# A change to a kernel

A Trainium2 kernel in raw Bass. Each change is traced through the code before it is run; then its result is given, and at the end why.

## The inputs

From the reference program:

~~~python
kernel_name = 'mk_conv_seq_d4_conv_nchw512_r2_819ffb'
~~~

The reference program's inputs, by name, type and shape:

~~~text
x: float32 [64, 256, 14, 14]
L0_conv_bn1_g: float32 [256]
L0_conv_bn1_b: float32 [256]
L0_conv_bn1_m: float32 [256]
L0_conv_bn1_v: float32 [256]
L0_conv_w_qkv_dw: float32 [256, 1, 3, 3]
L0_conv_w_qkv_pw: float32 [768, 256]
L0_conv_rel_table: float32 [169, 4]
L0_conv_w_out_dw: float32 [256, 1, 3, 3]
L0_conv_w_out_pw: float32 [256, 256]
L0_conv_bn2_g: float32 [256]
L0_conv_bn2_b: float32 [256]
L0_conv_bn2_m: float32 [256]
L0_conv_bn2_v: float32 [256]
L0_conv_w_mlp: float32 [256, 256]
L1_conv_gn_w: float32 [256]
L1_conv_gn_b: float32 [256]
L1_conv_qkv_w: float32 [768, 256]
L1_conv_qkv_b: float32 [768]
L1_conv_proj_w: float32 [256, 256]
L1_conv_proj_b: float32 [256]
L2_conv_norm_w: float32 [256]
L2_conv_norm_b: float32 [256]
L2_conv_qkv_w: float32 [768, 256]
L2_conv_qkv_b: float32 [768]
L2_conv_proj_w: float32 [256, 256]
L2_conv_proj_b: float32 [256]
L3_conv_gamma: float32 [256]
L3_conv_beta: float32 [256]
L3_conv_wq: float32 [256, 256]
L3_conv_bq: float32 [256]
L3_conv_wk: float32 [256, 256]
L3_conv_bk: float32 [256]
L3_conv_wv: float32 [256, 256]
L3_conv_bv: float32 [256]
L3_conv_wo: float32 [256, 256]
L3_conv_bo: float32 [256]
~~~

## The kernel

This version passes the check below. Parts that the changes do not touch are left out, as marked.

~~~python
import numpy as np
import concourse.bass as bass
from concourse import mybir
from contextlib import ExitStack
F32 = mybir.dt.float32
F32R = mybir.dt.float32r
I32 = mybir.dt.int32
ACT = mybir.ActivationFunctionType
ALU = mybir.AluOpType
AX = mybir.AxisListType
IMAGES, CH, SIDE = 64, 256, 14
TOK = SIDE * SIDE
HALF = TOK // 2
PAIRS = IMAGES // 2
KC = CH // 128
N2 = 2 * TOK
# ... lines 17 to 39 left out
GN1 = (35, 36, 37, 38)
L1_KV, L1_Q, L1_CTX, L1_OUT = (39, 40, 41, 42), (43, 44), (45, 46), (47, 48)
GN2 = (48, 49, 50, 51)
# ... lines 43 to 46 left out
UNITS = 2 * H2
L2_RDEN, L2_RT, L2_REP, L2_PROJ = ATT + UNITS, 73, (74, 75), (76, 77)
GN3 = (77, 78, 79, 80)
# ... lines 50 to 53 left out
W_SHAPES = {
    "bn_g": (128, 4), "bn_b": (128, 4), "bn_m": (128, 4), "bn_v": (128, 4),
    "dw1": (128, KC, 9), "frac": (128, 6),
# ... lines 57 to 63 stand in the diff
    "heads": (H2, KC, 128), "eye": (128, 128),
    "gn3_w": (128, 4), "gn3_b": (128, 4), "q3": (128, KC, CH), "k3": (128, KC, CH), "v3": (128, KC, CH),
# ... lines 66 to 72 stand in the diff
        def sb(name, shape, dt=F32):
            return ctx.enter_context(nc.sbuf_tensor(name, shape, dt))
        def sem(name):
            return ctx.enter_context(nc.semaphore(name))
        class Count:
            def __init__(self, name, per):
                self.sem, self.per = sem(name), per
            def at(self, p, k):
                return p * self.per + k
        class Bank:
# ... lines 83 to 88 stand in the diff
                self.filled, self.emptied = Count(name + "_filled", fills), Count(name + "_emptied", reads)
            def full(self, p, use):
                fills, _, f, _ = self.before[use]
                return self.filled.at(p, fills + f)
            def free(self, p, use):
                return self.emptied.at(p, self.before[use][1])
            def read(self, p, use):
                _, reads, _, r = self.before[use]
                return self.emptied.at(p, reads + r)
        def psum(name):
# ... lines 99 to 117 stand in the diff
        y1 = sb("y1", [128, KC, 2 * PAD, SIDE])
        rs_d = sb("rs_d", [128, 2 * SIDE, 6])
# ... lines 120 to 131 left out
        opad = sb("opad", [128, 2, 2 * PAD, PAD])
        y2 = sb("y2", [128, KC, 2 * PAD, SIDE])
# ... lines 134 to 139 stand in the diff
        rk = sb("rk", [HALF, 4])
        mq = sb("mq", [128, KC, 2])
# ... lines 142 to 145 left out
        rq = sb("rq", [128, KC, 2])
        cx = sb("cx", [128, 2, KC, CH])
# ... lines 148 to 153 stand in the diff
        nm2 = sb("nm2", [HALF, 2, 2])
        e2 = sb("e2", [HALF, 2, 2, TOK])
        den2 = sb("den2", [HALF, 4, H2])
        pt2 = sb("pt2", [HALF, 2, 2, TOK])
        a2 = sb("a2", [128, 2, KC, TOK])
        rden2 = sb("rden2", [HALF, 4, H2])
# ... lines 160 to 165 stand in the diff
        m3 = sb("m3", [HALF, 4])
        t3 = sb("t3", [HALF, 4])
# ... lines 168 to 174 left out
        class GroupNorm:
            def __init__(self, n):
# ... lines 177 to 179 left out
                self.group = sb(f"gn{n}_group", [128, 2, 4])
                self.v = sb(f"gn{n}_v", [128, 4])
                self.half = sb(f"gn{n}_half", [128, 4])
                self.y = sb(f"gn{n}_y", [128, 4])
                self.t = sb(f"gn{n}_t", [128, 4])
                self.scale = sb(f"gn{n}_scale", [128, 4])
                self.shift = sb(f"gn{n}_shift", [128, 4])
                self.stat_steps = Count(f"gn{n}_stat_steps", 9)
# ... lines 188 to 193 stand in the diff
        ps_b = psum("ps_b")
        bank_a = Bank("l0_attention", psum("ps_a"), [
            *uses("q0", "q1", "k"), *uses("v", reads=2), *uses("s0", "s1", "t0", "t1"), *uses("o0", "o1", reads=2)])
        bank_b = Bank("l0_tail", ps_b, uses("pw0", "pw1", "mlp0", "mlp1", "gn"))
        bank_n = Bank("l2_tail", ps_b, uses("rt", "rep0", "rep1", "proj0", "proj1", "gn"))
        bank_c = Bank("l1_main", psum("ps_c"), [
            *uses("kv0", "kv1", "kv2", "kv3"), *uses("q0", "q1", "ctx0", "ctx1", reads=2), *uses("out0", "out1")])
        bank_d = Bank("l2_head", psum("ps_d"), uses("gn", "q0", "k0", "v0", "q1", "k1", "v1"))
        bank_e = Bank("l3_main", psum("ps_e"), [
            *uses("v0", "v1", "v2", "v3", "q0", "q1"), *uses("s0", "s1", reads=2), *uses("t0", "t1"),
            *uses("o0", "o1", reads=2)])
        bank_s = Bank("l2_scores", psum("ps_s"), uses(*range(UNITS), reads=2))
        bank_t = Bank("l2_turned", psum("ps_t"), uses(*range(UNITS)))
        bank_o = Bank("l2_heads_out", psum("ps_o"), [(0, H2, 1), (1, H2, 1)])
        weights_in = sem("weights_in")
# ... lines 209 to 215 stand in the diff
        conv1_steps = Count("conv1_steps", KC * 9)
        resize_steps = Count("resize_steps", KC * 9)
        l0_soft_steps = Count("l0_soft_steps", 2 * 4)
        l0_exp_done = Count("l0_exp_done", 2)
        l0_probs = Count("l0_probs", 2)
        conv2_steps = Count("conv2_steps", KC * 9)
        act0_done = Count("act0_done", KC)
        k_less = Count("k_less", 4)
        k_exp_done = Count("k_exp_done", 4)
        k_rsum = Count("k_rsum", 4)
        k_scaled = Count("k_scaled", 4)
        q_less_steps = Count("q_less_steps", KC * 3)
        q_rsum = Count("q_rsum", KC)
        hop_done, out_ready = Count("hop_done", 16), Count("out_ready", 16)
        max2_done = Count("max2_done", UNITS)
        rden_done = Count("rden_done", 1)
        l3_less_steps = Count("l3_less_steps", 2 * 5)
        l3_rsum = Count("l3_rsum", 2)
# ... lines 234 to 239 stand in the diff
            with eng.Fori(LAST_LAG + 1, PAIRS - 1) as t:
                step(t)
            for t in range(PAIRS - 1, PAIRS + LAST_LAG):
                step(t)
        def pair_of(t, u, start):
            if start % SLOTS != u:
                return None
            p = t - start // SLOTS
            return p if not isinstance(t, int) or 0 <= p < PAIRS else None
        def linker(eng, count, p, k):
            done = [k]
            def link(ins):
                done[0] += 1
                ins.then_inc(count.sem, 1)
                eng.wait_ge(count.sem, count.at(p, done[0]))
# ... lines 255 to 259 left out
        def of_tile(i, tc):
            return slice(i * TOK + tc * HALF, i * TOK + (tc + 1) * HALF)
        def of_chunk(m):
            return slice(128 * m, 128 * (m + 1))
# ... lines 264 to 266 left out
            return tile[:, c].rearrange("p (i r) n -> p i r n", i=2)[:, :, 1:SIDE + 1, 1:SIDE + 1]
        def window(tile, c, k):
# ... lines 269 to 279 stand in the diff
                dst = w[name][:]
                if name in W_PARTS:
                    dst = dst[..., 0:W_PARTS[name]]
                sp.dma_start(dst, a[name]).then_inc(weights_in, 16)
            sp.wait_ge(weights_in, WEIGHTS)
            def alone():
                sp.sem_inc(sp_held, 1)
            def step(t):
                for u in range(SLOTS):
# ... lines 289 to 295 left out
                    if p is not None:
                        sp.wait_ge(bank_b.emptied.sem, bank_b.free(p, "pw0"))
# ... lines 298 to 301 left out
                    if p is not None:
                        sp.wait_ge(bank_c.emptied.sem, bank_c.read(p, "out1"))
# ... lines 304 to 316 left out
                    if p is not None:
                        sp.wait_ge(bank_e.emptied.sem, bank_e.read(p, "o1"))
# ... lines 319 to 321 left out
            run(sp, step)
            sp.wait_ge(stored.sem, stored.at(PAIRS, 0))
# ... lines 324 to 333 stand in the diff
                link = linker(pool, resize_steps, p, 9 * c)
                pool.wait_ge(conv1_steps.sem, conv1_steps.at(p, KC * 8 + c + 1))
# ... lines 336 to 338 left out
                frac_x = w["frac"][:].unsqueeze(1).broadcast_to([128, 2 * SIDE, 6])
                frac_y = w["frac"][:].unsqueeze(1).unsqueeze(3).broadcast_to([128, 2, 6, R7])
# ... lines 341 to 349 left out
                first = yr[:, c, :, 0, 0:T7].rearrange("p i (a b) -> p i a b", a=R7)
# ... lines 351 to 355 left out
            def normalized(p, n, bank, src, dst):
# ... lines 357 to 359 left out
                pool.wait_ge(bank.emptied.sem, bank.read(p, "gn"))
# ... lines 361 to 378 left out
                for c in range(KC):
                    for i in range(2):
                        j = 2 * c + i
                        alone()
                        g.tensor_scalar(dst[:, c, of_image(i)], src[:, c, of_image(i)], t.scale[:, j:j + 1],
                                        t.shift[:, j:j + 1], ALU.mult, ALU.add).then_inc(t.done.sem, 1)
            def step(t):
                for u in range(SLOTS):
                    for i in range(2):
                        p = pair_of(t, u, L0_SUM[i])
                        if p is not None:
                            pool.wait_ge(l0_soft_steps.sem, l0_soft_steps.at(p, 4 * (i + 1)))
                            pool.wait_ge(bank_a.emptied.sem, bank_a.free(p, "q0"))
# ... lines 392 to 407 left out
                    p = pair_of(t, u, GN1[2])
                    if p is not None:
                        pool.wait_ge(bank_c.emptied.sem, bank_c.free(p, "kv0"))
# ... lines 411 to 417 stand in the diff
                        pool.wait_ge(bank_e.emptied.sem, bank_e.free(p, "v0"))
                        normalized(p, 3, bank_n, x3, xn3)
# ... lines 420 to 423 left out
            run(pool, step)
        @block.scalar
# ... lines 426 to 434 stand in the diff
                        p = pair_of(t, u, ATT + n + 1)
                        if p is not None:
                            act.wait_ge(bank_t.filled.sem, bank_t.full(p, n))
                            act.wait_ge(bank_o.filled.sem, bank_o.filled.at(p, max(n - 1, 0)))
                            s.copy(turned(n), bank_t.t[0:HALF, 0:N2]).then_inc(bank_t.emptied.sem, 1)
                    for n in range(UNITS):
                        p = pair_of(t, u, ATT + n)
                        if p is not None:
# ... lines 443 to 448 left out
                            for tc in range(2):
                                s.activation(e2[:, n % 2, tc], bank_s.t[0:HALF, of_image(tc)], ACT.Exp,
                                             bias=nm2[:, n % 2, tc:tc + 1], accum_out=den2[:, 2 * i + tc, h:h + 1]
                                             ).then_inc(bank_s.emptied.sem, 1)
                    for i in range(2):
                        p = pair_of(t, u, ATT + H2 * (i + 1) + 1)
                        if p is not None:
                            act.wait_ge(bank_o.filled.sem, bank_o.full(p, i))
                            act.wait_ge(bank_n.emptied.sem, bank_n.free(p, "rt"))
                            s.copy(a2[:, i].rearrange("p c n -> p (c n)"), bank_o.t[:, 0:N2]).then_inc(bank_o.emptied.sem, 1)
# ... lines 459 to 477 left out
                    if p is not None:
                        act.wait_ge(bank_a.filled.sem, bank_a.full(p, "v"))
                        src = bank_a.t[:].rearrange("p (i m d) -> p i m d", i=2, m=2)
# ... lines 481 to 539 left out
                    for i in range(2):
                        p = pair_of(t, u, L2_V[i])
                        if p is not None:
                            act.wait_ge(bank_d.filled.sem, bank_d.full(p, f"v{i}"))
                            s.copy(v2[:, i].rearrange("p c n -> p (c n)"), bank_d.t[0:HALF, :]).then_inc(bank_d.emptied.sem, 1)
                    for j in range(4):
                        p = pair_of(t, u, L3_V[j])
                        if p is not None:
                            act.wait_ge(bank_e.filled.sem, bank_e.full(p, f"v{j}"))
                            s.copy(v3t[:, j], bank_e.t[0:HALF, 0:CH + 1]).then_inc(bank_e.emptied.sem, 1)
                    for c in range(KC):
                        p = pair_of(t, u, L3_Q[c])
                        if p is not None:
                            act.wait_ge(bank_e.filled.sem, bank_e.full(p, f"q{c}"))
                            s.activation(qt3[:, c], bank_e.t[:, 0:N2], ACT.Identity, bias=qu3[:, c:c + 1]
                                         ).then_inc(bank_e.emptied.sem, 1)
                    for i in range(2):
                        p = pair_of(t, u, L3_S[i])
                        if p is not None:
                            act.wait_ge(l3_less_steps.sem, l3_less_steps.at(p, 5 * (i + 1)))
                            for tc in range(2):
                                j = 2 * i + tc
                                s.activation(e3[:, j], bank_e.t[0:HALF, of_image(tc)], ACT.Exp, scale=SCALE3,
                                             bias=nm3[:, j:j + 1], accum_out=s3[:, j:j + 1]
                                             ).then_inc(bank_e.emptied.sem, 1)
                        p = pair_of(t, u, L3_T[i])
                        if p is not None:
# ... lines 567 to 572 stand in the diff
            v = nc.vector
            def rsqrt(link, x, half, y, tmp):
                link(v.tensor_scalar(half, x, -0.5, None, ALU.mult))
                link(v.tensor_scalar(y.bitcast(I32), x.bitcast(I32), -0.5, MAGIC, ALU.mult, ALU.add))
# ... lines 577 to 580 left out
            dve.wait_ge(weights_in, WEIGHTS)
            bn_done = [0]
            def bn_link(ins):
                bn_done[0] += 1
                ins.then_inc(bn_steps, 1)
                dve.wait_ge(bn_steps, bn_done[0])
            bn_link(v.tensor_scalar(bn_v[:], w["bn_v"][:], EPS, None, ALU.add))
            rsqrt(bn_link, bn_v[:], bn_half[:], bn_y[:], bn_t[:])
            bn_link(v.tensor_tensor(bn_scale[:], bn_y[:], w["bn_g"][:], ALU.mult))
            bn_link(v.tensor_tensor(bn_t[:], bn_scale[:], w["bn_m"][:], ALU.mult))
# ... lines 591 to 613 stand in the diff
                dve.wait_ge(bank.filled.sem, bank.filled.at(p, 0))
                for j in range(4):
                    v.bn_stats(t.stats[:, j], src[:, j // 2, of_image(j % 2)]).then_inc(t.stat_steps.sem, 1)
# ... lines 617 to 622 left out
                v.tensor_tensor(t.mine[:, 1], t.mine[:, 1], t.sq[:], ALU.add).then_inc(t.stats_ready.sem, 1)
            def group_means(p, n, bank):
                t = gn[n]
                dve.wait_ge(bank.filled.sem, bank.full(p, "gn"))
                dve.wait_ge(t.steps.sem, t.steps.at(p, 0))
                v.tensor_copy(t.group[:], bank.t[:, 0:8].rearrange("p (a b) -> p a b", a=2)).then_inc(bank.emptied.sem, 1)
            def step(t):
                for u in range(SLOTS):
                    for n in range(UNITS):
                        p = pair_of(t, u, ATT + n)
                        if p is not None:
                            dve.wait_ge(bank_s.filled.sem, bank_s.full(p, n))
# ... lines 635 to 663 left out
                    for k in range(9):
                        p = pair_of(t, u, CONV1[k])
                        if p is not None:
                            for c in range(KC):
                                dst, tap = y1[:, c, 0:CR], w["dw1"][:, c, k:k + 1]
# ... lines 669 to 671 left out
                                        dve.wait_ge(bank_a.emptied.sem, bank_a.read(p - 1, "q1"))
# ... lines 673 to 678 left out
                    for k in range(9):
                        p = pair_of(t, u, CONV2[k])
                        if p is not None:
                            for c in range(KC):
                                dst, tap = y2[:, c, 0:CR], w["dw2"][:, c, k:k + 1]
# ... lines 684 to 732 left out
                            link(v.tensor_scalar(mqb[:, c], mq[:, c], w["qb1"][:, c:c + 1], -1.0, ALU.add, ALU.mult))
                            v.tensor_scalar(bq_less[:, c], mqb[:, c], w["qb1"][:, c:c + 1], None, ALU.add
                                            ).then_inc(q_less_steps.sem, 1)
# ... lines 736 to 789 left out
                    for i in range(2):
                        p = pair_of(t, u, L3_S[i])
                        if p is not None:
                            both = slice(2 * i, 2 * i + 2)
                            dve.wait_ge(bank_e.filled.sem, bank_e.full(p, f"s{i}"))
# ... lines 795 to 802 left out
                        if p is not None:
                            dve.wait_ge(bank_e.emptied.sem, bank_e.read(p, f"s{i}"))
                            dve.wait_ge(p3_done.sem, p3_done.at(p, 0))
                            v.reciprocal(r3[:, 2 * i:2 * i + 2], s3[:, 2 * i:2 * i + 2]).then_inc(l3_rsum.sem, 1)
                    for i in range(2):
                        p = pair_of(t, u, L3_O[i])
                        if p is not None:
                            dve.wait_ge(bank_e.filled.sem, bank_e.full(p, f"o{i}"))
                            dve.wait_ge(out_ready.sem, out_ready.at(p, 16))
                            for m in range(KC):
# ... lines 813 to 818 stand in the diff
            def mm(dst, lhsT, rhs, start, stop):
                return nc.tensor.matmul(dst, lhsT, rhs, start=start, stop=stop)
# ... lines 821 to 826 stand in the diff
            for m in range(KC):
                last = product(bank_a.t[:, m * CH:(m + 1) * CH], lambda k: w["v1"][:, k, of_chunk(m)], lambda k: w["p1"][:, k])
            last.then_inc(fold_filled, 1)
            product(ps_b[0:HALF, 0:CH], lambda k: w["vb1_rep"][:, k], lambda k: w["p1"][:, k]).then_inc(fold_filled, 1)
            for m in range(KC):
                last = product(bank_c.t[:, m * CH:(m + 1) * CH], lambda k: w["q3"][:, k, of_chunk(m)], lambda k: w["k3"][:, k])
# ... lines 833 to 846 stand in the diff
                pe.wait_ge(bank_s.emptied.sem, bank_s.free(p, n))
                if n == 0:
                    pe.wait_ge(bank_d.emptied.sem, bank_d.read(p, "k0"))
                if n == 4:
                    pe.wait_ge(bank_d.emptied.sem, bank_d.read(p, "k1"))
                for tc in range(2):
                    last = mm(bank_s.t[0:HALF, of_image(tc)], q2[r:r + 32, c, of_tile(i, tc)],
                              k2[r:r + 32, c, of_image(i)], True, True)
                last.then_inc(bank_s.filled.sem, 1)
            def turn2(p, n):
                pe.wait_ge(bank_t.emptied.sem, bank_t.free(p, n))
                pe.wait_ge(bank_s.emptied.sem, bank_s.read(p, n))
                for tc in range(2):
                    for sc in range(2):
                        last = nc.tensor.transpose(bank_t.t[0:HALF, of_tile(sc, tc)],
                                                   e2[:, n % 2, tc, sc * HALF:(sc + 1) * HALF], eye[0:HALF, 0:HALF])
                last.then_inc(bank_t.filled.sem, 1)
            def values2(p, n):
                i, h = n // H2, n % H2
                c, r = h // 4, 32 * (h % 4)
                if h == 0:
                    pe.wait_ge(bank_o.emptied.sem, bank_o.free(p, i))
                    pe.wait_ge(bank_d.emptied.sem, bank_d.read(p, f"v{i}"))
# ... lines 870 to 872 left out
            def step(t):
                for u in range(SLOTS):
# ... lines 875 to 891 left out
                    if p is not None:
                        pe.wait_ge(bank_a.emptied.sem, bank_a.free(p, "k"))
                        pe.wait_ge(resize_steps.sem, resize_steps.at(p, 9 * KC))
                        for m in range(2):
                            last = product(bank_a.t[:, 2 * T7 * m:2 * T7 * (m + 1)], lambda k: w["k0"][:, k, of_chunk(m)],
# ... lines 897 to 899 left out
                    if p is not None:
                        pe.wait_ge(bank_a.emptied.sem, bank_a.free(p, "v"))
                        for i in range(2):
                            last = product(bank_a.t[:, i * CH:(i + 1) * CH],
                                           lambda k: yr[:, k, i].rearrange("p a n -> p (a n)"), lambda k: w["v0"][:, k])
                        last.then_inc(bank_a.filled.sem, 1)
                    for i in range(2):
                        p = pair_of(t, u, L0_S[i])
                        if p is not None:
                            pe.wait_ge(bank_a.emptied.sem, bank_a.free(p, f"s{i}"))
                            r = 64 * i
                            for j in range(8):
                                image, tc, m = j // 4, j // 2 % 2, j % 2
                                last = mm(bank_a.t[0:HALF, j * T7:(j + 1) * T7], q0[r:r + 64, m, of_tile(image, tc)],
# ... lines 914 to 916 left out
                        if p is not None:
                            pe.wait_ge(bank_a.emptied.sem, bank_a.free(p, f"t{i}"))
                            pe.wait_ge(l0_probs.sem, l0_probs.at(p, 2))
                            for tc in range(2):
                                for m in range(2):
                                    last = nc.tensor.transpose(bank_a.t[:, of_tile(m, tc)],
# ... lines 923 to 926 left out
                        if p is not None:
                            pe.wait_ge(bank_a.emptied.sem, bank_a.free(p, f"o{i}"))
                            for m in range(2):
                                last = mm(bank_a.t[:, of_image(m)], v0[:, i, m], pt0[:, i, m], True, True)
                            last.then_inc(bank_a.filled.sem, 1)
                    for c in range(KC):
                        p = pair_of(t, u, L0_PW[c])
                        if p is not None:
                            if c == 0 and not (isinstance(p, int) and p < 3):
                                pe.wait_ge(bank_n.emptied.sem, bank_n.free(p - 2, "rt"))
                            pe.wait_ge(bank_b.emptied.sem, bank_b.free(p, f"pw{c}"))
# ... lines 938 to 942 left out
                        if p is not None:
                            pe.wait_ge(bank_b.emptied.sem, bank_b.free(p, f"mlp{c}"))
# ... lines 945 to 947 left out
                    for n, stage, bank, group in ((1, GN1, bank_b, "group32"), (2, GN2, bank_d, "group8"),
                                                  (3, GN3, bank_n, "group8")):
                        p = pair_of(t, u, stage[1])
                        if p is not None:
                            pe.wait_ge(bank.emptied.sem, bank.free(p, "gn"))
                            pe.wait_ge(gn[n].stats_ready.sem, gn[n].stats_ready.at(p, 1))
                            mm(bank.t[:, 0:8], w[group][:], gn[n].mine[:].rearrange("p a b -> p (a b)"), True, True
                               ).then_inc(bank.filled.sem, 1)
                    for j in range(4):
# ... lines 957 to 971 stand in the diff
                            pe.wait_ge(bank_c.emptied.sem, bank_c.free(p, f"ctx{i}"))
                            pe.wait_ge(k_scaled.sem, k_scaled.at(p, 2 * (i + 1)))
                            for c in range(KC):
                                last = product(bank_c.t[:, c * CH:(c + 1) * CH], lambda k: kv[:, 2 * i + k, of_chunk(c)],
                                               lambda k: kv[:, 2 * i + k, CH:2 * CH])
                            last.then_inc(bank_c.filled.sem, 1)
                    for c in range(KC):
                        p = pair_of(t, u, L1_OUT[c])
                        if p is not None:
                            pe.wait_ge(bank_c.emptied.sem, bank_c.free(p, f"out{c}"))
                            for i in range(2):
                                last = product(bank_c.t[:, of_image(i)], lambda k: cx[:, i, k, of_chunk(c)],
                                               lambda k: qe[:, k, of_image(i)])
                            last.then_inc(bank_c.filled.sem, 1)
                    for c in range(KC):
                        for name, start in zip(("q", "k"), L2_QK[c]):
# ... lines 988 to 1003 stand in the diff
                        if p is not None:
                            values2(p, n)
                    p = pair_of(t, u, L2_RT)
                    if p is not None:
                        pe.wait_ge(bank_b.emptied.sem, bank_b.free(min(p + 3, PAIRS) if isinstance(p, int) else p + 3, "pw0"))
                        pe.wait_ge(bank_n.emptied.sem, bank_n.free(p, "rt"))
                        pe.wait_ge(rden_done.sem, rden_done.at(p, 1))
                        for j in range(4):
                            last = nc.tensor.transpose(bank_n.t[0:H2, j * HALF:(j + 1) * HALF], rden2[:, j],
                                                       eye[0:HALF, 0:HALF])
                        last.then_inc(bank_n.filled.sem, 1)
                    for i in range(2):
                        p = pair_of(t, u, L2_REP[i])
                        if p is not None:
                            pe.wait_ge(bank_n.emptied.sem, bank_n.free(p, f"rep{i}"))
                            for c in range(KC):
                                last = mm(bank_n.t[:, of_image(c)], w["heads"][:, c], rt2[:, of_image(i)], True, True)
                            last.then_inc(bank_n.filled.sem, 1)
                    for c in range(KC):
                        p = pair_of(t, u, L2_PROJ[c])
                        if p is not None:
                            pe.wait_ge(bank_n.emptied.sem, bank_n.free(p, f"proj{c}"))
                            product(bank_n.t[:, 0:N2], lambda k: w["p2"][:, k, of_chunk(c)], lambda k: a2[:, :, k]
                                    ).then_inc(bank_n.filled.sem, 1)
                    for j in range(4):
# ... lines 1029 to 1043 stand in the diff
                            pe.wait_ge(bank_e.emptied.sem, bank_e.free(p, f"s{i}"))
                            for tc in range(2):
                                last = product(bank_e.t[0:HALF, of_image(tc)], lambda k: qt3[:, k, of_tile(i, tc)],
                                               lambda k: xn3[:, k, of_image(i)])
                            last.then_inc(bank_e.filled.sem, 1)
                        p = pair_of(t, u, L3_T[i])
                        if p is not None:
                            pe.wait_ge(bank_e.emptied.sem, bank_e.free(p, f"t{i}"))
                            pe.wait_ge(p3_done.sem, p3_done.at(p, 2 * (i + 1)))
                            for tc in range(2):
                                for sc in range(2):
                                    last = nc.tensor.transpose(bank_e.t[0:HALF, of_tile(sc, tc)],
                                                               e3[:, 2 * i + tc, sc * HALF:(sc + 1) * HALF],
                                                               eye[0:HALF, 0:HALF])
                            last.then_inc(bank_e.filled.sem, 1)
                        p = pair_of(t, u, L3_O[i])
                        if p is not None:
                            pe.wait_ge(bank_e.emptied.sem, bank_e.free(p, f"o{i}"))
                            for m in range(KC):
                                last = product(bank_e.t[:, of_image(m)], lambda k: v3t[:, 2 * i + k, of_chunk(m)],
                                               lambda k: pt3[:, i, k])
                            last.then_inc(bank_e.filled.sem, 1)
            run(pe, step)
def rows(x):
    return np.ascontiguousarray(np.moveaxis(x.reshape(KC, 128, *x.shape[1:]), 0, 1))
def laid_out(v):
    z = {}
    both = lambda a, b: np.concatenate([rows(a), rows(b)], axis=1)
# ... lines 1072 to 1077 left out
    at = np.linspace(0.0, SIDE - 1, R7, dtype=np.float32)[:6]
# ... lines 1079 to 1089 left out
    at = (r[:, None] - kr[None] + R7 - 1) * side + (c[:, None] - kc[None] + R7 - 1)
    z["bias0"] = table[at].reshape(2, HALF, T7, 2, 2).transpose(1, 4, 0, 3, 2).reshape(HALF, 2, 4, T7)
    for n, size in ((32, 32), (8, 8)):
        z[f"group{n}"] = np.kron(np.eye(128 // size), np.full((size, size), 1.0 / size)).astype(np.float32)
# ... lines 1094 to 1100 stand in the diff
    z["gn2_w"], z["gn2_b"] = twice(v["L2_conv_norm_w"]), twice(v["L2_conv_norm_b"])
    q, k, u = v["L2_conv_qkv_w"].reshape(H2, 3, D2, CH).transpose(1, 0, 2, 3).reshape(3, CH, CH)
    qb, kb, ub = v["L2_conv_qkv_b"].reshape(H2, 3, D2).transpose(1, 0, 2).reshape(3, CH)
    z["q2"], z["k2"], z["v2"] = rows(q.T), rows(k.T), rows(u.T)
    z["qb2"], z["kb2"], z["vb2"] = rows(qb), rows(kb), rows(ub)
    z["p2"], z["pb2"] = rows(v["L2_conv_proj_w"].T), rows(v["L2_conv_proj_b"])
# ... lines 1107 to 1125 left out
~~~

## The check

Each version is built for the chip and then run in the instruction-level simulator with its race detector on. The run must end, and the outputs must be finite and agree with the reference within bounds. A version can fail by a data race, a semaphore race, a deadlock, NaN or inf, wrong values, a read of memory that it has not written, or a refusal by the build. The simulator fills memory that was never written with NaN and refuses most reads of bytes that still belong to an earlier tile.

## Change 1, to the kernel above

~~~diff
--- before.py
+++ after.py
@@ -57,7 +57,7 @@
     "q0": (128, KC, CH), "k0": (128, KC, CH), "v0": (128, KC, CH), "bias0": (HALF, 2, 4, T7),
     "dw2": (128, KC, 9), "o0": (128, KC, CH), "mlp0": (128, KC, CH),
     "gn1_w": (128, 4), "gn1_b": (128, 4), "group32": (128, 128), "group8": (128, 128),
-    "q1": (128, KC, CH), "qb1": (128, KC), "kv1": (128, KC, 2 * CH), "kvb1": (HALF, 2 * CH),
+    "q1": (128, KC, CH), "qb1": (128, KC), "k1": (128, KC, CH), "kvb1": (HALF, 2 * CH),
     "v1": (128, KC, CH), "vb1_rep": (128, KC, HALF), "p1": (128, KC, CH), "pb1": (128, KC),
     "gn2_w": (128, 4), "gn2_b": (128, 4), "q2": (128, KC, CH), "k2": (128, KC, CH), "v2": (128, KC, CH),
     "qb2": (128, KC), "kb2": (128, KC), "vb2": (128, KC), "p2": (128, KC, CH), "pb2": (128, KC),
@@ -66,7 +66,9 @@
     "o3": (128, KC, CH), "qb3": (128, KC), "kb3": (128, KC), "vb3": (128, KC), "ob3": (128, KC),
     "qb3_rep": (128, KC, HALF),
 }
-W_PARTS = {"kv1": CH, "kvb1": CH}
+W_PARTS = {"kvb1": CH}
+W_EARLY = ("k1", "q1", "v1", "vb1_rep", "p1", "q2", "k2", "v2", "vb2", "q3", "k3", "v3", "o3", "vb3", "qb3_rep")
+SPLIT = {"kv1": 2 * CH, "q1": CH, "q2": CH, "k2": CH, "v2": CH, "v3": CH + 2, "q3": CH}
 def build(nc, a):
     ctx = ExitStack()
     with ctx:
@@ -83,6 +85,7 @@
             def __init__(self, name, tensor, uses):
                 self.t = tensor
                 self.before, fills, reads = {}, 0, 0
+                self.first = uses[0][0]
                 for use, f, r in uses:
                     self.before[use] = (fills, reads, f, r)
                     fills, reads = fills + f, reads + r
@@ -99,19 +102,22 @@
             return ctx.enter_context(nc.psum_tensor(name, [128, 512], F32))
         w = {}
         for name, shape in W_SHAPES.items():
-            w[name] = sb("w_" + name, list(shape))
+            if name not in W_EARLY:
+                w[name] = sb("w_" + name, list(shape))
+        ws = {name: sb(f"ws_{name}", [128, 2, KC, columns], F32R) for name, columns in SPLIT.items()}
         bn_scale, bn_shift = sb("bn_scale", [128, 4]), sb("bn_shift", [128, 4])
         bn_v, bn_half = sb("bn_v", [128, 4]), sb("bn_half", [128, 4])
         bn_y, bn_t = sb("bn_y", [128, 4]), sb("bn_t", [128, 4])
-        kv1, kvb1 = w["kv1"], w["kvb1"]
+        kvb1 = w["kvb1"]
         qb2s = sb("qb2s", [128, KC])
         pb2 = sb("pb2", [128, KC])
-        q3 = sb("q3", [128, KC, CH])
-        v3 = sb("v3", [128, KC, CH + 1])
         qu3 = sb("qu3", [128, KC])
         ob3 = sb("ob3", [128, KC])
         bqk3 = sb("bqk3", [HALF, 1])
         x_in = sb("x_in", [128, KC, N2])
+        with ExitStack() as early:
+            for name in W_EARLY:
+                w[name] = early.enter_context(nc.sbuf_tensor("w_" + name, list(W_SHAPES[name]), F32))
         x_res = sb("x_res", [128, KC, N2])
         xpad = sb("xpad", [128, KC, 2 * PAD, PAD])
         CR = 2 * PAD - 2
@@ -134,6 +140,7 @@
         act0 = sb("act0", [128, KC, N2])
         x1 = sb("x1", [128, KC, N2])
         xn1 = sb("xn1", [128, KC, N2])
+        xs1 = sb("xs1", [128, 2, KC, N2], F32R)
         kv = sb("kv", [HALF, 4, 2 * CH])
         nmk = sb("nmk", [HALF, 4])
         sk = sb("sk", [HALF, 4])
@@ -148,6 +155,7 @@
         x2 = sb("x2", [128, KC, N2])
         x2b = sb("x2b", [128, KC, N2])
         xn2 = sb("xn2", [128, KC, N2])
+        xs2 = sb("xs2", [128, 2, KC, N2], F32R)
         q2 = sb("q2", [128, KC, N2])
         k2 = sb("k2", [128, KC, N2])
         v2 = sb("v2", [HALF, 2, 2, CH])
@@ -160,6 +168,7 @@
         rt2 = sb("rt2", [H2, 2 * TOK])
         x3 = sb("x3", [128, KC, N2])
         xn3 = sb("xn3", [128, KC, N2])
+        xs3 = sb("xs3", [128, 2, KC, N2], F32R)
         v3t = sb("v3t", [HALF, 4, CH + 1])
         rb3 = sb("rb3", [HALF, 4])
         qt3 = sb("qt3", [128, KC, N2])
@@ -188,6 +197,8 @@
                 self.stats_ready = Count(f"gn{n}_stats_ready", 1)
                 self.steps = Count(f"gn{n}_steps", 5 + 4 * NEWTON + 3)
                 self.done = Count(f"gn{n}_done", 4)
+                self.high = Count(f"gn{n}_high", KC)
+                self.low = Count(f"gn{n}_low", KC)
         gn = {1: GroupNorm(1), 2: GroupNorm(2), 3: GroupNorm(3)}
         def uses(*names, reads=1):
             return [(name, 1, reads) for name in names]
@@ -209,7 +220,8 @@
         consts_set = sem("consts_set")
         sp_held, pool_held, dve_held = sem("sp_held"), sem("pool_held"), sem("dve_held")
         bn_steps = sem("bn_steps")
-        fold_filled, fold_emptied = sem("fold_filled"), sem("fold_emptied")
+        fold_filled = sem("fold_filled")
+        early_high, early_steps = sem("early_high"), sem("early_steps")
         x_loaded = Count("x_loaded", 16)
         res_loaded = Count("res_loaded", 16)
         bn1_done = Count("bn1_done", KC)
@@ -234,6 +246,7 @@
         p3_done = Count("p3_done", 4)
         stored = Count("stored", 16)
         block = ctx.enter_context(nc.Block())
+        splits = ((1, GN1, bank_c, xn1, xs1), (2, GN2, bank_d, xn2, xs2), (3, GN3, bank_e, xn3, xs3))
         def run(eng, step):
             for t in range(-1, LAST_LAG + 1):
                 step(t)
@@ -269,11 +282,27 @@
             return tile[:, c, k // 3:k // 3 + CR, k % 3:k % 3 + SIDE]
         def turned(n):
             return pt2[:, n % 2].rearrange("p c n -> p (c n)")
+        def of_fold(k):
+            return slice(k * CH, (k + 1) * CH)
+        def early_sources():
+            def parts(name, k, src, at=0):
+                columns = slice(at, at + src.shape[-1])
+                return ws[name][:, 0, k, columns], ws[name][:, 1, k, columns], src
+            for k in range(KC):
+                yield parts("kv1", k, w["k1"][:, k])
+                for name in ("q1", "q2", "k2", "v2"):
+                    yield parts(name, k, w[name][:, k])
+            for k in range(KC):
+                yield parts("kv1", k, bank_a.t[:, of_fold(k)], CH)
+                yield parts("q3", k, bank_c.t[:, of_fold(k)])
+                yield parts("v3", k, (bank_d, bank_e)[k].t[:, 0:CH + 2])
         WEIGHTS = 16 * len(W_SHAPES)
         CONSTS = 5
         BN_STEPS = 3 + 3 * NEWTON + 3 + 1
         FOLDS = 6
-        FOLD_COPIES = 11
+        PLAIN = KC * 5
+        FOLDED = KC * 3
+        EARLY_STEPS = PLAIN + FOLDED + 5
         @block.sync
         def _(sp):
             for name in W_SHAPES:
@@ -324,10 +353,10 @@
         @block.gpsimd
         def _(pool):
             g = nc.gpsimd
+            pool.wait_ge(early_steps, EARLY_STEPS)
             for tile in (xpad, opad, yr, p0, v0):
                 g.memset(tile[:], 0.0).then_inc(consts_set, 1)
             pool.wait_ge(consts_set, CONSTS)
-            pool.wait_ge(weights_in, WEIGHTS)
             def alone():
                 pool.sem_inc(pool_held, 1)
             def resize(p, c):
@@ -411,7 +440,7 @@
                         normalized(p, 1, bank_b, x1, xn1)
                     p = pair_of(t, u, GN2[2])
                     if p is not None:
-                        pool.wait_ge(bank_d.emptied.sem, bank_d.free(p, "gn"))
+                        pool.wait_ge(gn[2].low.sem, gn[2].low.at(p, 0))
                         normalized(p, 2, bank_d, x2, xn2)
                     p = pair_of(t, u, GN3[2])
                     if p is not None:
@@ -426,9 +455,13 @@
         def _(act):
             s = nc.scalar
             act.wait_ge(weights_in, WEIGHTS)
+            for n, (high, low, src) in enumerate(early_sources()):
+                if n == PLAIN:
+                    act.wait_ge(fold_filled, FOLDS)
+                s.copy(high, src).then_inc(early_high, 1)
+            act.wait_ge(early_steps, EARLY_STEPS)
             act.wait_ge(bn_steps, BN_STEPS)
             act.wait_ge(consts_set, CONSTS)
-            act.wait_ge(fold_emptied, FOLD_COPIES)
             def step(t):
                 for u in range(SLOTS):
                     for n in range(1, UNITS, 2):
@@ -567,6 +600,13 @@
                             act.wait_ge(bank_e.filled.sem, bank_e.full(p, f"t{i}"))
                             s.copy(pt3[:, i].rearrange("p c n -> p (c n)"), bank_e.t[0:HALF, 0:N2]
                                    ).then_inc(bank_e.emptied.sem, 1)
+                    for n, stage, bank, src, dst in splits:
+                        p = pair_of(t, u, stage[3])
+                        if p is not None:
+                            act.wait_ge(bank.emptied.sem, bank.free(p, bank.first))
+                            for c in range(KC):
+                                act.wait_ge(gn[n].done.sem, gn[n].done.at(p, 2 * (c + 1)))
+                                s.copy(dst[:, 0, c], src[:, c]).then_inc(gn[n].high.sem, 1)
             run(act, step)
         @block.vector
         def _(dve):
@@ -591,23 +631,16 @@
             bn_link(v.tensor_tensor(bn_shift[:], w["bn_b"][:], bn_t[:], ALU.subtract))
             bn_link(v.tensor_scalar(qb2s[:], w["qb2"][:], SCALE2, None, ALU.mult))
             assert bn_done[0] == BN_STEPS
+            for n, (high, low, src) in enumerate(early_sources()):
+                dve.wait_ge(early_high, n + 1 if n < PLAIN else PLAIN + FOLDED)
+                v.tensor_tensor(low, src, high, ALU.subtract).then_inc(early_steps, 1)
             dve.wait_ge(fold_filled, FOLDS)
-            folded = [
-                v.tensor_copy(kv1[:, 0, CH:2 * CH], bank_a.t[:, 0:CH]),
-                v.tensor_copy(kv1[:, 1, CH:2 * CH], bank_a.t[:, CH:2 * CH]),
-                v.tensor_copy(kvb1[:, CH:2 * CH], ps_b[0:HALF, 0:CH]),
-                v.tensor_copy(q3[:, 0], bank_c.t[:, 0:CH]),
-                v.tensor_copy(q3[:, 1], bank_c.t[:, CH:2 * CH]),
-                v.tensor_copy(v3[:, 0], bank_d.t[:, 0:CH + 1]),
-                v.tensor_copy(v3[:, 1], bank_e.t[:, 0:CH + 1]),
-                v.tensor_tensor(pb2[:], bank_s.t[:, 0:KC], w["pb2"][:], ALU.add),
-                v.tensor_copy(qu3[:], bank_s.t[:, 2:2 + KC]),
-                v.tensor_tensor(ob3[:], bank_s.t[:, 4:4 + KC], w["ob3"][:], ALU.add),
-                v.tensor_copy(bqk3[:], bank_s.t[0:HALF, 6:7]),
-            ]
-            for ins in folded:
-                ins.then_inc(fold_emptied, 1)
-            dve.wait_ge(fold_emptied, FOLD_COPIES)
+            v.tensor_copy(kvb1[:, CH:2 * CH], ps_b[0:HALF, 0:CH]).then_inc(early_steps, 1)
+            v.tensor_tensor(pb2[:], bank_s.t[:, 0:KC], w["pb2"][:], ALU.add).then_inc(early_steps, 1)
+            v.tensor_copy(qu3[:], bank_s.t[:, 2:2 + KC]).then_inc(early_steps, 1)
+            v.tensor_tensor(ob3[:], bank_s.t[:, 4:4 + KC], w["ob3"][:], ALU.add).then_inc(early_steps, 1)
+            v.tensor_copy(bqk3[:], bank_s.t[0:HALF, 6:7]).then_inc(early_steps, 1)
+            dve.wait_ge(early_steps, EARLY_STEPS)
             def group_stats(p, n, src, bank):
                 t = gn[n]
                 link = linker(dve, t.stat_steps, p, 8)
@@ -813,6 +846,12 @@
                                 v.scalar_tensor_tensor(out=out[:, m, of_image(i)], in0=bank_e.t[:, of_image(m)],
                                                        scalar=ob3[:, m:m + 1], in1=out[:, m, of_image(i)],
                                                        op0=ALU.add, op1=ALU.add).then_inc(bank_e.emptied.sem, 1)
+                    for n, stage, bank, src, dst in splits:
+                        p = pair_of(t, u, stage[3])
+                        if p is not None:
+                            for c in range(KC):
+                                dve.wait_ge(gn[n].high.sem, gn[n].high.at(p, c + 1))
+                                v.tensor_tensor(dst[:, 1, c], src[:, c], dst[:, 0, c], ALU.subtract).then_inc(gn[n].low.sem, 1)
             run(dve, step)
         @block.tensor
         def _(pe):
@@ -821,6 +860,11 @@
             def product(dst, lhsT, rhs, ks=KC):
                 for k in range(ks):
                     ins = mm(dst, lhsT(k), rhs(k), k == 0, k == ks - 1)
+                return ins
+            def split_product(dst, lhsT, rhs):
+                terms = [(k, a, b) for k in range(KC) for a, b in ((0, 0), (0, 1), (1, 0))]
+                for k, a, b in terms:
+                    ins = mm(dst, lhsT(a, k), rhs(b, k), (k, a, b) == terms[0], (k, a, b) == terms[-1])
                 return ins
             eye = w["eye"]
             pe.wait_ge(weights_in, WEIGHTS)
@@ -833,14 +877,14 @@
             last.then_inc(fold_filled, 1)
             for m, t in enumerate((bank_d.t, bank_e.t)):
                 product(t[:, 0:CH], lambda k: w["v3"][:, k, of_chunk(m)], lambda k: w["o3"][:, k])
-                product(t[:, CH:CH + 1], lambda k: w["q3"][:, k, of_chunk(m)], lambda k: w["kb3"][:, k:k + 1]
-                        ).then_inc(fold_filled, 1)
+                product(t[:, CH:CH + 2], lambda k: w["q3"][:, k, of_chunk(m)],
+                        lambda k: w["kb3"][:, k:k + 1].broadcast_to([128, 2])).then_inc(fold_filled, 1)
             for m in range(KC):
                 product(bank_s.t[:, m:m + 1], lambda k: w["p2"][:, k, of_chunk(m)], lambda k: w["vb2"][:, k:k + 1])
                 product(bank_s.t[:, 2 + m:3 + m], lambda k: w["k3"][:, k, of_chunk(m)], lambda k: w["qb3"][:, k:k + 1])
                 product(bank_s.t[:, 4 + m:5 + m], lambda k: w["o3"][:, k, of_chunk(m)], lambda k: w["vb3"][:, k:k + 1])
             product(bank_s.t[0:HALF, 6:7], lambda k: w["qb3_rep"][:, k], lambda k: w["kb3"][:, k:k + 1]).then_inc(fold_filled, 1)
-            pe.wait_ge(fold_emptied, FOLD_COPIES)
+            pe.wait_ge(early_steps, EARLY_STEPS)
             pe.wait_ge(consts_set, CONSTS)
             def scores2(p, n):
                 i, c, r = n // H2, (n % H2) // 4, 32 * (n % 4)
@@ -957,15 +1001,15 @@
                         p = pair_of(t, u, L1_KV[j])
                         if p is not None:
                             pe.wait_ge(bank_c.emptied.sem, bank_c.free(p, f"kv{j}"))
-                            pe.wait_ge(gn[1].done.sem, gn[1].done.at(p, 4))
-                            product(bank_c.t[0:HALF, :], lambda k: xn1[:, k, of_tile(j // 2, j % 2)],
-                                    lambda k: kv1[:, k]).then_inc(bank_c.filled.sem, 1)
+                            pe.wait_ge(gn[1].low.sem, gn[1].low.at(p, KC))
+                            split_product(bank_c.t[0:HALF, :], lambda a, k: xs1[:, a, k, of_tile(j // 2, j % 2)],
+                                          lambda b, k: ws["kv1"][:, b, k]).then_inc(bank_c.filled.sem, 1)
                     for c in range(KC):
                         p = pair_of(t, u, L1_Q[c])
                         if p is not None:
                             pe.wait_ge(bank_c.emptied.sem, bank_c.free(p, f"q{c}"))
-                            product(bank_c.t[:, 0:N2], lambda k: w["q1"][:, k, of_chunk(c)], lambda k: xn1[:, k]
-                                    ).then_inc(bank_c.filled.sem, 1)
+                            split_product(bank_c.t[:, 0:N2], lambda a, k: ws["q1"][:, a, k, of_chunk(c)],
+                                          lambda b, k: xs1[:, b, k]).then_inc(bank_c.filled.sem, 1)
                     for i in range(2):
                         p = pair_of(t, u, L1_CTX[i])
                         if p is not None:
@@ -988,16 +1032,17 @@
                             p = pair_of(t, u, start)
                             if p is not None:
                                 pe.wait_ge(bank_d.emptied.sem, bank_d.free(p, f"{name}{c}"))
-                                pe.wait_ge(gn[2].done.sem, gn[2].done.at(p, 4))
-                                product(bank_d.t[:, 0:N2], lambda k: w[f"{name}2"][:, k, of_chunk(c)],
-                                        lambda k: xn2[:, k]).then_inc(bank_d.filled.sem, 1)
+                                pe.wait_ge(gn[2].low.sem, gn[2].low.at(p, KC))
+                                split_product(bank_d.t[:, 0:N2], lambda a, k: ws[f"{name}2"][:, a, k, of_chunk(c)],
+                                              lambda b, k: xs2[:, b, k]).then_inc(bank_d.filled.sem, 1)
                     for i in range(2):
                         p = pair_of(t, u, L2_V[i])
                         if p is not None:
                             pe.wait_ge(bank_d.emptied.sem, bank_d.free(p, f"v{i}"))
                             for tc in range(2):
-                                last = product(bank_d.t[0:HALF, tc * CH:(tc + 1) * CH], lambda k: xn2[:, k, of_tile(i, tc)],
-                                               lambda k: w["v2"][:, k])
+                                last = split_product(bank_d.t[0:HALF, tc * CH:(tc + 1) * CH],
+                                                     lambda a, k: xs2[:, a, k, of_tile(i, tc)],
+                                                     lambda b, k: ws["v2"][:, b, k])
                             last.then_inc(bank_d.filled.sem, 1)
                     for n in range(UNITS):
                         p = pair_of(t, u, ATT + n + 2)
@@ -1029,15 +1074,15 @@
                         p = pair_of(t, u, L3_V[j])
                         if p is not None:
                             pe.wait_ge(bank_e.emptied.sem, bank_e.free(p, f"v{j}"))
-                            pe.wait_ge(gn[3].done.sem, gn[3].done.at(p, 4))
-                            product(bank_e.t[0:HALF, 0:CH + 1], lambda k: xn3[:, k, of_tile(j // 2, j % 2)],
-                                    lambda k: v3[:, k]).then_inc(bank_e.filled.sem, 1)
+                            pe.wait_ge(gn[3].low.sem, gn[3].low.at(p, KC))
+                            split_product(bank_e.t[0:HALF, 0:CH + 2], lambda a, k: xs3[:, a, k, of_tile(j // 2, j % 2)],
+                                          lambda b, k: ws["v3"][:, b, k]).then_inc(bank_e.filled.sem, 1)
                     for c in range(KC):
                         p = pair_of(t, u, L3_Q[c])
                         if p is not None:
                             pe.wait_ge(bank_e.emptied.sem, bank_e.free(p, f"q{c}"))
-                            product(bank_e.t[:, 0:N2], lambda k: q3[:, k, of_chunk(c)], lambda k: xn3[:, k]
-                                    ).then_inc(bank_e.filled.sem, 1)
+                            split_product(bank_e.t[:, 0:N2], lambda a, k: ws["q3"][:, a, k, of_chunk(c)],
+                                          lambda b, k: xs3[:, b, k]).then_inc(bank_e.filled.sem, 1)
                     for i in range(2):
                         p = pair_of(t, u, L3_S[i])
                         if p is not None:
@@ -1094,7 +1139,7 @@
     z["gn1_w"], z["gn1_b"] = twice(v["L1_conv_gn_w"]), twice(v["L1_conv_gn_b"])
     q, k, u = np.split(v["L1_conv_qkv_w"], 3)
     qb, kb, ub = np.split(v["L1_conv_qkv_b"], 3)
-    z["q1"], z["qb1"], z["kv1"], z["v1"] = rows(q.T), rows(qb), rows(k.T), rows(u)
+    z["q1"], z["qb1"], z["k1"], z["v1"] = rows(q.T), rows(qb), rows(k.T), rows(u)
     z["kvb1"] = np.broadcast_to(kb, (HALF, CH))
     z["vb1_rep"] = np.broadcast_to(rows(ub)[:, :, None], (128, KC, HALF))
     z["p1"], z["pb1"] = rows(v["L1_conv_proj_w"].T), rows(v["L1_conv_proj_b"])
~~~

### Trace

1. The diff, in order.
   - `W_SHAPES`: `kv1` becomes `k1` at (128, KC, CH).
   - `W_PARTS` keeps only `kvb1`. `W_EARLY` (15 names) and `SPLIT` (7 names) are new.
   - `Bank.first` is new.
   - Early weights go in a nested `ExitStack` after `x_in`, so `x_res` and later tensors reuse those bytes. `ws` tiles are new; `q3` and `v3` go.
   - `xs1`, `xs2`, `xs3` are new F32R tiles, with `high` and `low` counts per norm.
   - `fold_emptied` goes; `early_high` and `early_steps` come. `early_sources` and its constants are new.
   - Pool waits on `early_steps` before its memsets and loses its `weights_in` wait; its GN2 wait changes.
   - ACT and DVE get early loops and `splits` loops.
   - PE gets `split_product`, a two-column fold, and `low` waits.
   - The host renames `kv1` to `k1`.

2. Early counts. `PLAIN = KC * 5` = 10: per k the generator yields k1, q1, q2, k2, v2. `FOLDED` = 6: bank_a, bank_c and one of bank_d/bank_e, for two k. ACT makes 16 `early_high` increments. DVE makes 16 from the loop plus kvb1, pb2, qu3, ob3, bqk3, which is 21; `EARLY_STEPS` = 10 + 6 + 5 = 21. `FOLDS` = 6 matches one increment each for bank_a, ps_b, bank_c, bank_d, bank_e and bank_s. The counts agree.

3. Can the prologue lock? PE folds need only `weights_in`. ACT trips 0 to 9 need nothing more; trip 10 waits for 6 folds. DVE trip 0 waits for 1, trip 9 for 10, trips 10 to 15 for 16. ACT waits on `early_steps` only after its 16 copies, and `consts_set` comes from Pool after 21 steps. No cycle exists.

4. PSUM in the prologue. ACT reads a, c, d and e after all six folds. Could DVE read one of those banks meanwhile? Its first PSUM source is n = 10, with `PLAIN + FOLDED` required, so ACT has finished. The ps_b and bank_s reads come later still. PE returns to PSUM after 21. By the PSUM page of the Trainium skill, two engines on one bank and quadrant collide even for reads; the wait for 16 prevents that here.

5. Written before read, by name. `ws["kv1"]` has 512 columns: k1 fills 0:256, bank_a fills 256:512, for k = 0 and 1, both halves. q1, q2, k2, v2 and q3 fill 256 columns. v3 has 258, read from `t[:, 0:CH + 2]`. The fold now writes `CH:CH + 2` with a step-0 moving operand of two columns, so column 257 is finite. Its start flag clears bits over the bank but leaves the finished data in 0:256. `v3t` still copies only `0:CH + 1`. All columns read are written.

6. Overlap of the early weights. `x_res` takes 2·392·4 = 3136 bytes, covering k1 (2048) and 1088 bytes of q1. Who may write the reused bytes early? Pool memsets follow `early_steps` 21; ACT and DVE main loops follow it too. PE's own reads end before the sixth fold, and step 21 needs that.

7. SP has no such wait. Could its `x_res` load overwrite k1 while ACT or DVE reads it? The load appears to follow `sp.wait_ge(bank_b.emptied.sem, bank_b.free(p, "pw0"))`, which is 0 for p = 0 and holds nothing back. The other brake is program order: SP issues x_in for later pairs first, and a reload of the single `x_in` needs its reader to finish, which is a main-loop instruction behind `early_steps`. The run begins at t = -1, suggesting x_in(0) there and x_in(1) at t = 0. The bank_b wait for pair p needs pair p-1's "gn" read, near slot 36 less SLOTS. The sharing of ps_b by PW at about 31 + 3·SLOTS and L2 tail work ending near 79 suggests SLOTS of about 16, so x_res(0) sits near slot 20 or later, at t = 1, behind x_in(1). Lines 289 to 295 and 298 to 301 are left out, so this is likely rather than shown.

8. Pool lost `weights_in`. It reads `w["frac"]`. DVE waits `weights_in` before any `early_steps` increment, and Pool waits for 21 of them, so the DMA data is ordered before Pool.

9. `xs1` for one pair. Pool writes xn1 in order j = 0..3. ACT waits `done.at(p, 2)` for c = 0 and `done.at(p, 4)` for c = 1, matching j = 2c + i. DVE waits `high.at(p, c + 1)`; PE waits `low.at(p, 2)`. For p = 5, the waits are 22 and 24 on `done`, 11 and 12 on `high`, and 12 on `low`. Each count grows on one engine.

10. Reuse of the `xs` tiles. ACT overwrites them after `bank.free(p, bank.first)`. For bank_c, "kv0" gives p times the total reads, so every kv and q product of p-1 has completed and been emptied. For bank_e, "v0" does the same. For bank_d, "gn" is first and its threshold covers q, k, v of p-1. DVE's low write follows the same pair's high, so it inherits that order.

11. Reuse of `xn`. Pool n = 1 still waits for bank_c's previous pair, whose products needed low, hence both split readers of xn1. Pool n = 2 now waits `low.at(p, 0)` = 2p, the last reader of xn2 for p-1; `normalized` also waits `bank.read(p, "gn")`, above the removed wait. xn3 is still read by the F32 score product: PE has waited on `gn[3].low`, behind done 4, and bank_e's "v0" wait covers the old readers. The removed `done` waits on PE are thereby replaced.

12. Main-loop deadlock. Splits sit at slots 38, 51 and 80, one after Pool's 37, 50 and 79. PE's L1_KV begins at 39. ACT and DVE both run splits last in a slot and in the same n order. DVE waits on ACT's split; ACT's split waits on Pool's previous slot and an older pair's bank reads. None waits on a later DVE split. No cycle is visible; the exact L2_QK and L3_V slots are left out.

13. Operand legality. F32R meets F32R in every `split_product`, output is F32 PSUM, columns are 512, 392, 256 or 258, all within a bank. `high` is on ACT, `low` on DVE with at most one PSUM input. SBUF inputs of each DVE subtraction start at partition 0. Pool gains no PSUM access.

14. Values. Terms are (k,0,0), (k,0,1), (k,1,0) for k = 0, 1: six matmuls, start on the first and stop on the last. The dropped low·low term is second order. The Trainium skill does not say how ACT rounds to float32r, but hi plus lo rebuilds the source either way.

15. Space. ws adds 16·2050 = 32800 bytes, xs adds 18816. Removed permanent tiles come to about 30 KB, so growth is near 21 KB. The full total cannot be formed with lines 120 to 131, 142 to 145 and 168 to 174 left out. The visible tiles leave room below about 208 KiB, though not a wide margin.

16. Weighing. No printed line produces a fault. The riskiest new access is the SP load of `x_res` over k1 and q1; it most likely closes through SP's order behind the reload of x_in, in unprinted lines. Space is the second doubt. The `xs` reuse closes by `act.wait_ge(bank.emptied.sem, bank.free(p, bank.first))`. The forecast is that the version passes.

Verdict before the run: it passes the check (chance of passing: 80 in 100).

### Result

The version passed the check.

## Why change 1 passed

A near version failed with a data race:

~~~text
PsumBankConflict: PSUM bank conflict (core 0): DVE READ(ps_a) and the earlier Activation READ(ps_a) both use PSUM bank 1, partitions 0-31, and nothing orders them: the earlier instruction is Activation instruction #14 and engine DVE is only synchronized with Activation instructions through #11.
Prior Instruction I-2512 : ACT TensorCopy out=[dt.float32r@ws_kv1_set+768:[[2048, 128], [1, 256]]] in=[dt.float32@ps_a_set+256:[[512, 128], [1, 256]]]  update:S[early_high]++1
[cut]
~~~

From that version to this one:

~~~diff
--- before.py
+++ after.py
@@ -633,5 +633,5 @@
             assert bn_done[0] == BN_STEPS
             for n, (high, low, src) in enumerate(early_sources()):
-                dve.wait_ge(early_high, n + 1)
+                dve.wait_ge(early_high, n + 1 if n < PLAIN else PLAIN + FOLDED)
                 v.tensor_tensor(low, src, high, ALU.subtract).then_inc(early_steps, 1)
             dve.wait_ge(fold_filled, FOLDS)
~~~

The tightest place is the prologue, where ACT and DVE walk the same `early_sources()` list and both read the fold banks. Trips 0 to 9 have SBUF sources. Trips 10 to 15 read `bank_a`, `bank_c`, then `bank_d`, and again `bank_a`, `bank_c`, then `bank_e`, so ACT returns to `bank_a` at trip 13.

The near version waited `early_high` at `n + 1`. At trip 10 that is 11, enough for the data, but ACT's 14th copy (n = 13) was free to read the same bank. The message fits: DVE is synchronized through Activation #11, and the prior ACT instruction #14 reads `ps_a` at +256 and writes `ws_kv1` at +768, the k = 1 fold. The DVE instruction is cut from the message; it is likely trip 10, reading `bank_a.t[:, of_fold(0)]`. The two read different columns.

The deciding rule is the PSUM page's, and the message enforces it: two engines may not be unordered on one bank and quadrant, even when both only read. In this version `n + 1 if n < PLAIN else PLAIN + FOLDED` makes DVE wait for 16, all of ACT's early copies, before its first PSUM read. ACT then touches PSUM only after `act.wait_ge(early_steps, EARLY_STEPS)`, that is 21, which includes all of DVE's early reads.

On a chip. No chip run of this version is shown, and a pass in the simulator leaves that open.

The trace in hindsight. The forecast was right. Step 4 decided it: it puts DVE's first PSUM source at n = 10 behind `PLAIN + FOLDED` and cites the read-read collision. Its counts recompute: 10, 6, 16 and 21. Step 14's "hi plus lo rebuilds the source either way" is unproven, since `low` is written to F32R too; the run shows only values within bounds. Step 7 guessed slot numbers and SLOTS from left-out lines; the pass settles, for the simulator, that `x_res` over the early weights raised no race. Step 15's total could not be formed; its 32800, 18816 and roughly 21 KB recompute, and the build found room. Step 12 left unprinted slots open; the run ended.

To carry over. When two engines walk one list of PSUM sources with a per-item wait, check whether the leading engine can reach a later item in the bank the trailing engine is still reading; read against read in one bank and quadrant needs ordering too.
